# A change to a kernel

A Trainium2 kernel in raw Bass. Each change is traced through the code before it is run; then its result is given, and at the end why.

## The inputs

From the reference program:

~~~python
kernel_name = 'mk_recurrent_d2_jaxref_r8_34a7ce'
~~~

The reference program's inputs, by name, type and shape:

~~~text
L0_attn_x: float32 [4, 1024, 128]
L0_attn_k1: float32 [16, 128]
L0_attn_k2: float32 [16, 128]
L0_attn_k3: float32 [16, 128]
L0_attn_a1: float32 [16, 64, 1]
L0_attn_a2: float32 [16, 64, 1]
L0_attn_b1: float32 [16, 64, 1]
L0_attn_b2: float32 [16, 64, 1]
L0_attn_c: float32 [16, 64, 1]
L0_attn_value_weight: float32 [16, 128, 64]
L0_attn_output_weight: float32 [16, 128, 64]
L0_ffn_norm_w: float32 [128]
L0_ffn_w_macro: float32 [4, 128]
L0_ffn_w_micro: float32 [4, 2, 128]
L0_ffn_w1: float32 [8, 256, 128]
L0_ffn_w2: float32 [8, 128, 256]
L1_attn_rby: float32 [3]
L1_attn_Wq: float32 [128, 128]
L1_attn_bq: float32 [128]
L1_attn_Wk: float32 [128, 128]
L1_attn_bk: float32 [128]
L1_attn_Wv: float32 [128, 128]
L1_attn_bv: float32 [128]
L1_attn_Wo: float32 [128, 128]
L1_attn_bo: float32 [128]
L1_attn_ln_gamma: float32 [128]
L1_attn_ln_beta: float32 [128]
L1_ffn_wqkv: float32 [2, 128, 1536]
L1_ffn_q_scale: float32 [2, 64]
L1_ffn_k_scale: float32 [2, 64]
L1_ffn_wo: float32 [2, 512, 128]
L1_ffn_ln_g: float32 [2, 128]
L1_ffn_ln_b: float32 [2, 128]
L1_ffn_w1: float32 [2, 128, 682]
L1_ffn_b1: float32 [2, 682]
L1_ffn_w2: float32 [2, 341, 128]
L1_ffn_b2: float32 [2, 128]
~~~

## The kernel

This version passes the check below. Parts that the changes do not touch are left out, as marked.

~~~python
from contextlib import ExitStack
import numpy as np
import concourse.bass as bass
from concourse import mybir
from concourse.alu_op_type import AluOpType as ALU
ACT = mybir.ActivationFunctionType
F32 = mybir.dt.float32
BF16 = mybir.dt.bfloat16
I32 = mybir.dt.int32
AX = mybir.AxisListType.X
B, N, W = 4, 1024, 128
P = 128
T = N // P
HALF = 512
H0, A0 = 16, 64
NPOS = 64
HA = H0 * A0
CH = HA // P
E, F = 8, 256
NG, EPG = 4, 2
LOOPS = 2
FC = E * F // P
H1, DK = 16, 8
GH, NGRP = 4, 4
PCS = 3
PARTS_W = 24
Q_STACK = ((0, 1, 2), (3, 4), (5,))
K_STACK = ((0, 3, 5), (1, 4), (2,))
STACK = DK * 6
PIECES_M = 2
HALVES = 2 * NGRP
UNITS = HALVES * T
MPH = 32
AHEAD = MPH + 6
CATCH_UP = 8
HL, DL, WIN = 8, 64, 64
INNER = HL * DL
HID = W * 4 * 2 // 3
LAG = 4
EARLY = 1
DEPTH = 2
FU = 6
LO, HI = range(T // 2), range(T // 2, T)
HC = [(c, min(P, HID - c)) for c in range(0, HID, P)]
KEYS = 2 * WIN
TWO_PI = 2.0 * np.pi
MAGIC = 1.5 * 2.0 ** 23
RSQRT_SEED = float(0x5F3759DF)
PM = 0.1 * float(np.sin(2.0 * np.pi * 0.25))
EPS_ADAPTIVE = 0.1 * float(np.sin(2.0 * np.pi * 0.5))
ENGINES = 4
def build(nc, d, out):
    with ExitStack() as ctx:
        def sb(name, shape, dt=F32):
            return ctx.enter_context(nc.sbuf_tensor(name, shape, dt))
        def sem(name):
            return ctx.enter_context(nc.semaphore(name))
        PS = ctx.enter_context(nc.psum_tensor("PS", [P, 8, HALF], F32))
        def pair(i):
            return PS[:, i:i + 2, :].rearrange("p a n -> p (a n)")
        res = {}
        for name, shape, dt in RESIDENT:
# ... lines 63 to 84 left out
        tmp2 = sb("tmp2", [P, T, W])
        xa, s1 = s_at, zz
        xn = xn2
        xT = sb("xT", [P, N])
# ... lines 89 to 96 left out
        def take(shape, dt=F32, at=None):
            n = int(np.prod(shape))
            words = n if dt == F32 else (n + 1) // 2
            if at is None:
                at = used[0]
                used[0] += words
            assert at + words <= 22272, (shape, at, words)
            v = arena[:, at:at + words]
            if dt == BF16:
                v = v.bitcast(BF16)
            names = " ".join(f"d{i}" for i in range(len(shape)))
            return v.rearrange(f"p ({names}) -> p {names}", **{f"d{i}": s for i, s in enumerate(shape)})
        nrow = take([N])
        u_a = take([2, N])
# ... lines 111 to 125 left out
        AB = take([2, T, H0])
# ... lines 127 to 158 left out
        QS = take([NGRP, 2, N], BF16)
        KS = take([NGRP, 2, N], BF16)
        vaug = take([T, H1, 32])
        pb = take([8, N])
        qkf, qkr = [v[:].rearrange("p (q t) w -> p q (t w)", q=2) for v in (xf, tmp2)]
        qk3 = take([2, 3, N], BF16, route_end)
        on = tmp[:].rearrange("p t w -> p (t w)")
        den_t = tmp2[:].rearrange("p t w -> p (t w)")
        o_t = xT[:]
        MOVED = DK * GH * (NGRP - 1)
        tok_all = x_in[:].rearrange("p t w -> p (t w)")
        tok_o, tok_r = tok_all[:, 0:32 * T], tok_all[:, 32 * T:(32 + GH) * T]
        mxp = take([2, GH, T // 2, 2])
        mneg = take([2, MPH // 2])
        msp = take([2, PIECES_M, P], BF16)
        used[0] = 0
        kT = take([4, WIN + N])
# ... lines 176 to 184 left out
        after = used[0]
        pl = take([3, 2, 4, KEYS])
        pt = take([2, 2, 4, P])
        olT = x_in[:].rearrange("p (q c) n -> p q c n", c=4)
        part = [take([2 * INNER], F32, after + i * 2 * INNER) for i in range(4)]
        hT = take([N], F32, after + 4 * 2 * INNER)
        flat = [v[:].rearrange("p t w -> p (t w)") for v in (tmp, x_in, s_at, tmp2)]
        qk_a = flat[0:2] + part[0:3] + [xT[:]]
        qk_b = flat[2:4]
        qk_sq = [[part[3], v[:].rearrange("p t w -> p (t w)")] for v in (xf, xn2)]
        used[0] = 4 * (WIN + N)
        gl = take([2, HALF])
        hg = take([3, N])
        names = """out_gone xnT_ps xnT lg clipped ex c3 c3T_ps c3T rs den_ps ab ab3 ab3T_ps ab3T v_ps vsb x_ps cv sm bx_ps bsb ax_ps t1 ub o s_ps s
        xr xrT_ps xrT rt rt_read rt_in rt_ex up_ps hs y ym z g0 xn2
        xa xaT_ps xaT q_ps k_ps v1_ps qkf bf1 r1 bf2 bf3 vaug scr_w qs_loaded0 qs_loaded1 qs_loaded2 qs_loaded3 mx_ps mx mneg mT_ps msp m_scr m_row
        st_ps p pv on on_moved ot_ps tn ob_ps otn xab op_ps op_rd x2 s1
        sh_ps hsh0 hsh1 hcp_v hT_ps hT hT_late qkv_ps sq rotb rqe qkr kq_ps kq vl s_lps ml p_exp pn ssq ssq_ok rq0 rot vz ptd pt_ps pt o_lps olT ol_ps xf
        ffn_tile g_ps a_ps gl hg y2_ps xb gfin obuf
        cleared dve_step act_step arrive""".split()
        l0_names = names[1:names.index("xn2")]
        turn_names = ["out_gone", "cleared", "dve_step", "act_step", "arrive"]
        S = {n: sem(n) for n in names}
        go, x_loaded, out_done, xn_tiles = sem("go"), sem("x_loaded"), sem("out_done"), sem("xn_tiles")
        S0 = {n: sem(n) for n in "w_loaded k_loaded one_set one_w dve0 act0 u_ready sn p_ps p_read2".split()}
        def stepper(eng, s):
            n = [0]
            def link(ins):
                n[0] += 1
                ins.then_inc(s, 1)
                eng.wait_ge(s, n[0])
            return link
        up_ring = []
        for k in range(2 * LOOPS):
            for e in range(E):
# ... lines 220 to 225 left out
                if k == 3:
                    up_ring += [(v, 0, 0) for v in {5: ("xaT",), 6: ("q", "k"), 7: ("v",)}.get(e, ())]
        up_ring += [(v, 1, 0) for v in ("xaT", "q", "k", "v")]
        up_at = {v: i for i, v in enumerate(up_ring)}
        def up_bank(kind, k, c):
            return up_at[kind, k, c] % 4
        ring = []
        for h in range(HALVES):
            for n in range(MPH):
                ring.append(("mx", h, n))
                if n == 1 and 2 <= h:
                    ring.append(("mT", h - 1, 0))
            if h == 0 or h == HALVES - 1:
                ring.append(("mT", h, 0))
        ring_at = {v: i for i, v in enumerate(ring)}
        def ring_bank(kind, h, n):
            i = ring_at[kind, h, n]
            return i % 8 if i < MPH else 5 + i % 3
        ring_last, bank_user = [], {}
        for i, v in enumerate(ring):
            ring_last.append(bank_user.get(ring_bank(*v)))
            bank_user[ring_bank(*v)] = v
        def stack_of(v, g, r):
            return v[GH * g:GH * g + GH].rearrange("(s r) i n -> r i s n", r=2)[r]
        def hT_bank(l, i):
            return (1, 2 if l == 0 else 6)[i]
        def bc(v, shape, axis):
            return v.unsqueeze(axis).broadcast_to(shape)
        def meet(eng, b):
            eng.drain().then_inc(S["arrive"], 1)
            eng.wait_ge(go, b + 1)
        block = ctx.enter_context(nc.Block())
        @block.sync
        def _(sp):
# ... lines 260 to 265 left out
            for h in range(H1):
                sp.dma_start(d["scr_k"][h, STACK:STACK + PIECES_M], one_f[0:PIECES_M, 0]).then_inc(S0["one_w"], 16)
            sp.wait_ge(S0["one_w"], 16 * H1)
            scr_q, scr_k, scr_m = d["scr_q"], d["scr_k"], d["scr_m"]
            sp.dma_start(x_in[:], d["x"][0].rearrange("(t p) w -> p t w", p=P)).then_inc(x_loaded, 16)
            sp.sem_inc(S["out_gone"], 1)
            with sp.Fori(0, B) as b:
                x_next = d["x"][bass.ds(b + 1, 1)].rearrange("a (t p) w -> p (a t) w", p=P)
                ob_ = out[bass.ds(b, 1)].rearrange("a (t p) w -> p (a t) w", p=P)
                for hf in range(2):
                    cols = slice(HALF * hf, HALF * hf + HALF)
                    for i in ((0, 2) if hf else (0, 1, 2)):
                        for qk in range(2):
                            sp.wait_ge(S["bf%d" % (i + 1)], 2 * hf + qk + 1)
                            for slot in (K_STACK if qk else Q_STACK)[i]:
                                sp.dma_start((scr_k if qk else scr_q)[:, DK * slot:DK * slot + DK, cols],
                                             qk3[:, qk, i, cols]).then_inc(S["scr_w"], 16)
                sp.wait_ge(S["scr_w"], 16 * PARTS_W)
                def load_group(g):
                    for r in range(2 if g else 1):
                        sp.dma_start(QS[64 * r:64 * r + STACK, g], stack_of(scr_q, g, r)).then_inc(S["qs_loaded%d" % g], 16)
                        sp.dma_start(KS[64 * r:64 * r + STACK + PIECES_M, g], stack_of(scr_k, g, r))\
                            .then_inc(S["qs_loaded%d" % g], 16)
                def load_max(h):
                    g, hq = h // 2, h % 2
                    sp.wait_ge(S["msp"], h + 1)
                    if h >= 2:
                        sp.wait_ge(S["m_row"], 32 * h)
                    sp.dma_start(scr_m[h % 2].rearrange("i (r c) -> r i c", c=P), msp[0:MPH // 2, h % 2])\
                        .then_inc(S["m_scr"], 16)
                    sp.wait_ge(S["m_scr"], 16 * (h + 1))
                    rows = scr_m[h % 2].rearrange("i (s r n) -> r i s n", r=2, n=HALF)
                    for r in range(2):
                        sp.dma_start(QS[64 * r + STACK:64 * r + STACK + PIECES_M, g, :, HALF * hq:HALF * hq + HALF],
                                     rows[r]).then_inc(S["m_row"], 16)
                def move_out(g):
                    sp.wait_ge(S["on"], 2 * g + 2)
                    for j in range(GH):
                        h = GH * g + j
                        sp.dma_start(o_t[DK * h:DK * h + DK], on[32 * j:32 * j + DK]).then_inc(S["on_moved"], 16)
                        sp.dma_start(den_t[DK * h:DK * h + DK], on[32 * j + DK:32 * j + 2 * DK])\
                            .then_inc(S["on_moved"], 16)
                load_group(0)
                sp.wait_ge(S["qs_loaded0"], 16 * 4)
                load_group(1)
                for h in range(HALVES):
                    if h == HALVES - 1:
                        move_out(NGRP - 2)
                    load_max(h)
                    if h in (0, 2):
                        load_group(2 + h // 2)
                    if h >= 3 and h % 2 == 1 and h < HALVES - 1:
                        move_out((h - 3) // 2)
                for n in l0_names:
                    sp.sem_clear(S[n])
                for l in range(DEPTH):
                    for t in range(T):
                        sp.wait_ge(S["vl"], l * T + t + 1)
# ... lines 324 to 354 left out
        def _(pool):
            with pool.Fori(0, B) as b:
# ... lines 357 to 367 left out
                pool.wait_ge(S["s"], T)
                pool.memset(vaug[:, :, :, DK:32], 1.0).then_inc(S["cleared"], 1)
                for k in range(2 * LOOPS):
                    half = slice(T // 2 * (k % 2), T // 2 * (k % 2) + T // 2)
                    for e in range(E - 1):
# ... lines 373 to 377 left out
                        pool.tensor_tensor(zz[:, half], src[:, half], ym[:, m % 4], ALU.add).then_inc(S["z"], 1)
                pool.wait_ge(S["xaT_ps"], T)
                pool.tensor_tensor(s1[:], xa[:], bc(res["bo"][:], [P, T, W], 1), ALU.add).then_inc(S["xab"], 1)
                pool.wait_ge(S["on"], HALVES)
                pool.memset(kT[:, :, 0:WIN], 0.0).then_inc(S["cleared"], 1)
# ... lines 383 to 411 left out
        def _(act):
# ... lines 413 to 428 left out
            with act.Fori(0, B) as b:
# ... lines 430 to 435 left out
                def move_v(c):
                    act.wait_ge(S["v_ps"], c + 1)
                    if c >= 2:
                        act.wait_ge(S["cv"], c - 1)
                        act.wait_ge(S["ub"], c - 1)
                    act.copy(vsb[:, c % 2], pair(0)).then_inc(S["vsb"], 1)
# ... lines 442 to 463 left out
                def rows_in(hf):
                    act.wait_ge(S["xaT_ps"], 4 * hf + 4)
                    act.copy(xT[:, HALF * hf:HALF * hf + HALF], PS[:, up_bank("xaT", hf, 0), :]).then_inc(S["xaT"], 1)
                def project(hf):
                    cols = slice(HALF * hf, HALF * hf + HALF)
                    act.wait_ge(S["q_ps"], hf + 1)
                    act.activation(qkf[:, 0], PS[:, up_bank("q", hf, 0), :], ACT.Identity, bias=bqc, scale=cq)\
                        .then_inc(S["qkf"], 1)
                    act.wait_ge(S["k_ps"], hf + 1)
                    act.activation(qkf[:, 1], PS[:, up_bank("k", hf, 0), :], ACT.Identity, bias=res["bk"][:, 0:1])\
                        .then_inc(S["qkf"], 1)
                    for qk in range(2):
                        act.wait_ge(S["qkf"], 2 * hf + qk + 1)
                        act.copy(qk3[:, qk, 0, cols], qkf[:, qk]).then_inc(S["bf1"], 1)
                def second_part(hf):
                    for qk in range(2):
                        act.wait_ge(S["r1"], 2 * hf + qk + 1)
                        act.copy(qk3[:, qk, 1, HALF * hf:HALF * hf + HALF], qkr[:, qk]).then_inc(S["bf2"], 1)
                for k in range(2 * LOOPS):
                    for e in range(E):
# ... lines 484 to 505 left out
                            act.activation(tmp[:, 0:T // 2], zz[:, 0:T // 2], ACT.Silu).then_inc(S["g0"], 1)
                        if k == 3 and e == 5:
                            rows_in(0)
                        if k == 3 and e == 6:
                            project(0)
                second_part(0)
                act.wait_ge(S["z"], 4 * E)
                act.activation(tmp[:, T // 2:T], zz[:, T // 2:T], ACT.Silu).then_inc(S["g0"], 1)
                rows_in(1)
                project(1)
                second_part(1)
                for qk in range(2):
                    act.wait_ge(S["bf2"], 2 + qk + 1)
                    for slot in (K_STACK if qk else Q_STACK)[1]:
                        act.dma_start(d["scr_k" if qk else "scr_q"][:, DK * slot:DK * slot + DK, HALF:N],
                                      qk3[:, qk, 1, HALF:N]).then_inc(S["scr_w"], 16)
                act.wait_ge(S["scr_w"], 16 * PARTS_W)
                act.dma_start(QS[64:64 + STACK, 0], stack_of(d["scr_q"], 0, 1)).then_inc(S["qs_loaded0"], 16)
                act.dma_start(KS[64:64 + STACK + PIECES_M, 0], stack_of(d["scr_k"], 0, 1)).then_inc(S["qs_loaded0"], 16)
                for n in range(2 * UNITS + 3):
                    if n < 2 * UNITS:
                        act.wait_ge(S["st_ps"], n + 1)
                        if n >= 8:
                            act.wait_ge(S["pv"], n // 2 - 3)
                        act.activation(pb[:, n % 8], pair(2 * (n % 2)), ACT.Exp).then_inc(S["p"], 1)
                    if n >= 16 and n % 16 == 2:
                        h = n // 16 - 1
                        g, hq = h // 2, h % 2
                        act.wait_ge(S["pv"], T * (h + 1))
                        if g and hq == 0:
                            act.wait_ge(S["on_moved"], 128 * g)
                        act.copy(on[:, HALF * hq:HALF * hq + HALF], PS[:, 4, :]).then_inc(S["on"], 1)
                for l in range(DEPTH):
                    for i in range(2):
# ... lines 540 to 543 left out
                    def keep(t):
                        u = l * T + t
                        act.wait_ge(S["kq_ps"], 2 * u + 1)
                        act.copy(qT[:, :, P * t:P * t + P], PS[:, 6, :].rearrange("p (c n) -> p c n", c=4)).then_inc(S["kq"], 1)
                        act.wait_ge(S["kq_ps"], 2 * u + 2)
                        act.copy(kT[:, :, WIN + P * t:WIN + P * t + P],
                                 PS[:, 7, :].rearrange("p (c n) -> p c n", c=4)).then_inc(S["kq"], 1)
# ... lines 551 to 593 left out
                    def normed(i):
                        act.wait_ge(S["hT_ps"], 16 * l + 8 + 4 * i + 4)
                        act.activation(xT[:, i * HALF:i * HALF + HALF], PS[:, 1 + i, :], ACT.Identity,
                                       bias=res["ln_b"][:, l:l + 1], scale=res["ln_g"][:, l:l + 1])\
                            .then_inc(S["hT"], 1)
# ... lines 599 to 615 left out
        def _(dve):
# ... lines 617 to 623 left out
            def link(ins):
                k0[0] += 1
                ins.then_inc(S0["dve0"], 1)
                dve.wait_ge(S0["dve0"], k0[0])
# ... lines 628 to 669 left out
            for l in range(DEPTH):
                for qk in range(2):
                    if qk == 0:
                        link(dve.tensor_scalar(res["qk_scale"][:, l, 0], res["qk_scale"][:, l, 0], 8.0, None, ALU.mult))
                    link(dve.tensor_tensor(rot_c[:, l, :, qk], rot_src[:, :, 2 * qk],
                                           bc(res["qk_scale"][:, l, qk, 0], [P, T, DL], 1), ALU.mult))
                    link(dve.tensor_tensor(rot_s[:, l, :, qk], rot_src[:, :, 2 * qk + 1],
                                           bc(res["qk_scale"][:, l, qk, 1], [P, T, DL], 1), ALU.mult))
            dve.wait_ge(S0["p_ps"], 2 * CH)
            link(dve.tensor_copy(p1.rearrange("p t h -> p (t h)"), PS[:, 0, 0:T * H0]))
# ... lines 680 to 682 left out
            def rsqrt(v, y, t_, steps=3):
                link(dve.tensor_scalar(t_.bitcast(I32), v.bitcast(I32), 1, None, ALU.logical_shift_right))
                link(dve.tensor_scalar(y.bitcast(I32), t_.bitcast(I32), -1.0, RSQRT_SEED, ALU.mult, ALU.add))
                for _ in range(steps):
                    link(dve.scalar_tensor_tensor(t_, y, -0.5, y, ALU.mult, ALU.mult))
                    link(dve.tensor_tensor(t_, t_, v, ALU.mult))
                    link(dve.scalar_tensor_tensor(y, t_, 1.5, y, ALU.add, ALU.mult))
            def moments(eps, ts):
                a = slice(ts[0], ts[-1] + 1)
                for t in ts:
                    ins = dve.bn_aggr(mv[:, t], st6[:, t])
                link(ins)
                link(dve.tensor_scalar(var[:, a], mv[:, a, 1], eps, None, ALU.add))
                y, t_ = nr_y[:, a], nr_t[:, a]
                link(dve.tensor_scalar(t_.bitcast(I32), var[:, a].bitcast(I32), 1, None, ALU.logical_shift_right))
                link(dve.tensor_scalar(y.bitcast(I32), t_.bitcast(I32), -1.0, RSQRT_SEED, ALU.mult, ALU.add))
            def newton(ts):
                a = slice(ts[0], ts[-1] + 1)
                v, y, t_ = var[:, a], nr_y[:, a], nr_t[:, a]
                link(dve.scalar_tensor_tensor(t_, y, -0.5, y, ALU.mult, ALU.mult))
                link(dve.tensor_tensor(t_, t_, v, ALU.mult))
                link(dve.scalar_tensor_tensor(y, t_, 1.5, y, ALU.add, ALU.mult))
            def offsets(ts):
                a = slice(ts[0], ts[-1] + 1)
                link(dve.scalar_tensor_tensor(nmr[:, a], mv[:, a, 0], -1.0, nr_y[:, a], ALU.mult, ALU.mult))
            def norm_scales(src, eps, ts=range(T)):
                for t in ts:
                    ins = dve.bn_stats(st6[:, t], src[:, t])
                link(ins)
                moments(eps, ts)
                for _ in range(3):
                    newton(ts)
                offsets(ts)
            def norm_apply(src, dst, done, ts=range(T)):
                for t in ts:
                    dve.tensor_scalar(dst[:, t], src[:, t], nr_y[:, t:t + 1], nmr[:, t:t + 1],
                                      ALU.mult, ALU.add).then_inc(done, 1)
# ... lines 720 to 722 left out
            with dve.Fori(0, B) as b:
                link = stepper(dve, S["dve_step"])
                def rms_scales(src, dst, ts):
                    a = slice(ts[0], ts[-1] + 1)
                    for t in ts:
                        ins = dve.tensor_tensor_reduce(dst[:, t], src[:, t], src[:, t], 1.0, 0.0, ALU.mult, ALU.add,
                                                       var[:, t:t + 1])
                    link(ins)
                    link(dve.tensor_scalar(var[:, a], var[:, a], 1.0 / W, 1e-6, ALU.mult, ALU.add))
                    rsqrt(var[:, a], nr_y[:, a], nr_t[:, a])
                def rms_apply(src, dst, ts):
                    for t in ts:
                        dve.tensor_scalar(dst[:, t], src[:, t], nr_y[:, t:t + 1], None, ALU.mult).then_inc(S["xr"], 1)
                def route_read(r, a, m_ps):
                    dve.wait_ge(S["rt"], r + 1)
                    dve.tensor_copy(lr[:, a].rearrange("p t c -> p (t c)"), m_ps).then_inc(S["rt_read"], 1)
                def route_in(r, a):
                    mac, mic = lr[:, a, 0:NG], lr[:, a, NG:12].rearrange("p t (g e) -> p t g e", e=EPG)
                    emac, emic = re[:, a, 0:NG], re[:, a, NG:12].rearrange("p t (g e) -> p t g e", e=EPG)
                    nt = a.stop - a.start
                    dve.wait_ge(S["rt_read"], r + 1)
                    link(dve.tensor_reduce(rsm[:, a, 0], mac, AX, ALU.max))
                    link(dve.tensor_reduce(rsm[:, a, 1:5], mic, AX, ALU.max))
                    link(dve.tensor_tensor(emac, mac, bc(rsm[:, a, 0], [P, nt, NG], 2), ALU.subtract))
                    dve.tensor_tensor(emic, mic, bc(rsm[:, a, 1:5], [P, nt, NG, EPG], 3), ALU.subtract)\
                        .then_inc(S["rt_in"], 1)
# ... lines 749 to 762 left out
                    link(dve.tensor_tensor(c2, c2, bc(res["before"][:], sq4, 1), ALU.mult))
# ... lines 764 to 833 left out
                def last_z(k):
                    half = slice(T // 2 * (k % 2), T // 2 * (k % 2) + T // 2)
                    m = E * k + E - 1
                    dve.wait_ge(S["ym"], m + 1)
                    dve.wait_ge(S["z"], m)
                    dve.tensor_tensor(zz[:, half], zz[:, half], ym[:, m % 4], ALU.add).then_inc(S["z"], 1)
                def gate(hf):
                    half = slice(T // 2 * hf, T // 2 * hf + T // 2)
                    dve.wait_ge(S["g0"], hf + 1)
                    link(dve.tensor_tensor(tmp[:, half], tmp[:, half], s_at[:, half], ALU.mult))
                    link(dve.tensor_tensor(x1[:, half], x_in[:, half], tmp[:, half], ALU.add))
                    ts = range(T // 2 * hf, T // 2 * hf + T // 2)
                    norm_scales(x1, 1e-5, ts)
                    norm_apply(x1, xn2, S["xn2"], ts)
                def placed(hf):
                    half = slice(T // 2 * hf, T // 2 * hf + T // 2)
                    dve.wait_ge(S["xn2"], T // 2 * (hf + 1))
                    dve.tensor_tensor(xa[:, half], xn2[:, half], pe_tok[:, half], ALU.add).then_inc(S["xa"], 1)
                def values_in(hf):
                    dve.wait_ge(S["v1_ps"], hf + 1)
                    dve.wait_ge(S["cleared"], 1)
                    dve.tensor_tensor(vaug[:, 4 * hf:4 * hf + 4, :, 0:DK],
                                      PS[:, up_bank("v", hf, 0), :].rearrange("p (t h c) -> p t h c", t=4, c=DK),
                                      bc(res["bv"].rearrange("p (h c) -> p h c", c=DK), [P, 4, H1, DK], 1), ALU.add)\
                        .then_inc(S["vaug"], 1)
                def rest(hf):
                    for qk in range(2):
                        dve.wait_ge(S["bf1"], 2 * hf + qk + 1)
                        dve.tensor_tensor(qkr[:, qk], qkf[:, qk], qk3[:, qk, 0, HALF * hf:HALF * hf + HALF], ALU.subtract)\
                            .then_inc(S["r1"], 1)
                def third(hf):
                    cols = slice(HALF * hf, HALF * hf + HALF)
                    for qk in range(2):
                        dve.wait_ge(S["bf2"], 2 * hf + qk + 1)
                        dve.tensor_tensor(qk3[:, qk, 2, cols], qkr[:, qk], qk3[:, qk, 1, cols], ALU.subtract)\
                            .then_inc(S["bf3"], 1)
                for k in range(2 * LOOPS):
                    for e in range(E):
# ... lines 872 to 883 left out
                            ts = range(T // 2 * nh, T // 2 * nh + T // 2)
                            nx = slice(ts[0], ts[-1] + 1)
                            if e == 0:
                                dve.wait_ge(S["z"], E * k)
                                dve.wait_ge(S["out_gone"], 1)
                                rms_scales(zz, tmp2, ts)
                                rms_apply(zz, tmp2, ts)
                            if e == 4:
                                route_read(k, nx, PS[:, up_bank("rt", k + 1, 0), 0:T // 2 * 12])
                                route_in(k, nx)
                            if e == 5:
                                route_out(k, nx)
                        if k == 3 and e == 2:
                            gate(0)
                            placed(0)
                values_in(0)
                rest(0)
                last_z(3)
                third(0)
                gate(1)
                placed(1)
                rest(1)
                values_in(1)
                third(1)
                def max_rows(h):
                    rows = slice(0, MPH // 2)
                    dve.wait_ge(S["mT_ps"], h + 1)
                    if h >= 2:
                        dve.wait_ge(S["m_scr"], 16 * (h - 1))
                    m_ps = PS[rows, ring_bank("mT", h, 0), 0:P]
                    link(dve.tensor_copy(msp[rows, h % 2, 0], m_ps))
                    dve.tensor_tensor(msp[rows, h % 2, 1], m_ps, msp[rows, h % 2, 0], ALU.subtract)\
                        .then_inc(S["msp"], 1)
                for h in range(HALVES):
                    for n in range(MPH):
                        t, hf, j = n // 8, n // 2 % 2, n // 4 % 2 * 2 + n % 2
                        dve.wait_ge(S["mx_ps"], h * MPH + n + 1)
                        dve.tensor_reduce(mxp[:, h % 2, j, t, hf:hf + 1], PS[:, ring_bank("mx", h, n), :], AX, ALU.max)\
                            .then_inc(S["mx"], 1)
                        if n == 2 and h >= 2:
                            max_rows(h - 1)
                    dve.wait_ge(S["mx"], (h + 1) * MPH)
                    link(dve.tensor_reduce(mneg[:, h % 2], mxp[:, h % 2].rearrange("p j t f -> p (j t) f"),
                                           AX, ALU.max))
                    dve.tensor_scalar(mneg[:, h % 2], mneg[:, h % 2], -1.0, None, ALU.mult).then_inc(S["mneg"], 1)
                    if h == 0 or h == HALVES - 1:
                        max_rows(h)
                dve.wait_ge(S["msp"], HALVES)
                def token_norm(i):
                    dve.wait_ge(S["ot_ps"], i + 1)
                    v = PS[:, 6 + i, :].rearrange("p (q c) -> p q c", c=32)
                    half = T // 2 * GH
                    r = tok_r[:, half * i:half * i + half]
                    o = tok_o[:, half * DK * i:half * DK * (i + 1)].rearrange("p (q d) -> p q d", d=DK)
                    link(dve.reciprocal(r, v[:, :, DK]))
                    dve.scalar_tensor_tensor(o, v[:, :, 0:DK], ofac, bc(r, [P, half, DK], 2), ALU.mult, ALU.mult)\
                        .then_inc(S["tn"], 1)
                def rows_back(i):
                    dve.wait_ge(S["ob_ps"], i + 1)
                    dve.tensor_copy(o_t[MOVED:P, HALF * i:HALF * i + HALF], PS[MOVED:P, 6 + i, :]).then_inc(S["otn"], 1)
# ... lines 944 to 950 left out
                def shifted_half(l, i):
                    if i == 0:
                        dve.memset(hT[64:P, 0:1], 0.0).then_inc(S["hT_late"], 1)
                    dve.wait_ge(S["hT_ps"], 16 * l + 4 * i + 4)
                    n = HALF - i
                    dve.tensor_copy(hT[64:P, HALF * i + 1:HALF * i + 1 + n], PS[64:P, hT_bank(l, i), 0:n])\
                        .then_inc(S["hT_late"], 1)
# ... lines 958 to 961 left out
                def take_sum():
                    dve.wait_ge(S["op_ps"], 1)
                    v = s1.rearrange("p t w -> p (t w)")
                    dve.tensor_tensor(v, pair(6), v, ALU.add).then_inc(S["op_rd"], 1)
                for l in range(DEPTH):
# ... lines 967 to 985 left out
                    def inverse(k):
                        y, v, w = rq[:, k:k + 2], ssq[:, k:k + 2], rqt[:, k:k + 2]
                        dve.wait_ge(S["rq0"], (l * T + k) // 2 + 1)
                        link(dve.reciprocal(y, w))
                        link(dve.scalar_tensor_tensor(w, y, -0.5, y, ALU.mult, ALU.mult))
                        link(dve.tensor_tensor(w, w, v, ALU.mult))
                        dve.scalar_tensor_tensor(y, w, 1.5, y, ALU.add, ALU.mult).then_inc(S["rqe"], 2)
# ... lines 993 to 1012 left out
                    def own_half(t):
                        dve.wait_ge(S["xf"], 2 * T * l + t + 1)
                        dve.tensor_copy(tmp[:, t, 0:64], xf[:, t, 0:64]).then_inc(S["hcp_v"], 1)
                    def late_stats(t):
                        if t < T - 2:
                            dve.wait_ge(S["hsh%d" % (t % 2)], 32 * (l * (T // 2 - 1) + t // 2 + 1))
                            dve.wait_ge(S["hcp_v"], (T + 1) * l + t + 1)
                        else:
                            dve.wait_ge(S["hcp_v"], (T + 1) * (l + 1))
                        return dve.bn_stats(st6[:, t], tmp[:, t])
                    for u in range(T + 6):
                        n = T * l + u
# ... lines 1025 to 1077 left out
                    def gated(v):
                        n = FU * l + v
                        i, hf = v % 3, v // 3
                        m = HC[i][1]
                        dve.wait_ge(S["gl"], n + 1)
                        dve.wait_ge(S["a_ps"], n + 1)
                        dve.scalar_tensor_tensor(hg[0:m, i, HALF * hf:HALF * hf + HALF], PS[0:m, 5 + n % 2, :],
                                                 res["b1a"][0:m, l * 3 + i:l * 3 + i + 1], gl[0:m, n % 2], ALU.add, ALU.mult)\
                            .then_inc(S["hg"], 1)
                    def last_add(i):
                        dve.wait_ge(S["y2_ps"], 2 * l + i + 1)
                        v = tmp2[:, 4 * i:4 * i + 4].rearrange("p t w -> p (t w)")
                        o = xf[:, 4 * i:4 * i + 4].rearrange("p t w -> p (t w)")
                        dve.tensor_tensor(o, v, PS[:, 7 * i, :], ALU.add).then_inc(S["xf"], T // 2)
# ... lines 1092 to 1135 left out
        def _(pe):
            def mm(o, w, v, start=True, stop=True, **kw):
                return pe.matmul(o, w, v, start=start, stop=stop, **kw)
            pe.wait_ge(S0["w_loaded"], 16 * len(RESIDENT))
            for i in range(2):
# ... lines 1141 to 1148 left out
            def transposes(src, bank, ready, done, base=0, ts=range(T)):
                for t in ts:
                    if ready:
                        pe.wait_ge(S[ready], base + t + 1)
                    pe.transpose(PS[:, bank + (t - ts[0]) // 4, P * (t % 4):P * (t % 4) + P], src[:, t], ident[:])\
                        .then_inc(S[done], 1)
            with pe.Fori(0, B) as b:
# ... lines 1156 to 1162 left out
                def values(c):
                    if c:
                        pe.wait_ge(S["vsb"], c)
                    for hf in range(2):
                        ins = mm(PS[:, hf, :], res["vw"][:, P * c:P * c + P], xT[:, HALF * hf:HALF * hf + HALF])
                    ins.then_inc(S["v_ps"], 1)
                def spread(bank, at, v, c, done):
                    for hf in range(2):
                        ins = mm(PS[:, bank + hf, :], pick[at:at + PCS * H0, P * c:P * c + P],
                                 v[at:at + PCS * H0, HALF * hf:HALF * hf + HALF], tile_position=(at, 0))
                    ins.then_inc(S[done], 1)
# ... lines 1174 to 1193 left out
                def out_product(c):
                    pe.wait_ge(S["o"], c + 1)
                    for t in range(T):
                        ins = mm(PS[:, 6 + t // 4, W * (t % 4):W * (t % 4) + W], oT[:, c % 2, P * t:P * t + P],
                                 res["wo0"][:, c], start=(c == 0 and t % 4 == 0), stop=(c == CH - 1),
                                 skip_group_check=True)
                    ins.then_inc(S["s_ps"], 1)
# ... lines 1201 to 1218 left out
                def up_free(i):
                    if i >= 4:
# ... lines 1221 to 1225 left out
                        elif kind == "rt":
                            pe.wait_ge(S["rt_read"], k)
                        elif kind == "xaT":
                            pe.wait_ge(S["xaT"], k + 1)
                        elif kind == "v":
                            pe.wait_ge(S["vaug"], k + 1)
                        else:
                            pe.wait_ge(S["qkf"], 2 * k + (2 if kind == "k" else 1))
                def up(k, c):
                    hf = k % 2
                    up_free(up_at["up", k, c])
                    src = xr0T if k < 2 else xT
                    mm(PS[:, up_bank("up", k, c), :], res["w1e"][:, P * c:P * c + P],
                       src[:, HALF * hf:HALF * hf + HALF]).then_inc(S["up_ps"], 1)
                def rows_of(hf):
                    up_free(up_at["xaT", hf, 0])
                    pe.wait_ge(S["xa"], hf + 1)
                    for t in range(4):
                        pe.transpose(PS[:, up_bank("xaT", hf, 0), P * t:P * t + P], xa[:, 4 * hf + t], ident[:])\
                            .then_inc(S["xaT_ps"], 1)
                def project(hf):
                    pe.wait_ge(S["xaT"], hf + 1)
                    for kind, w in (("q", res["wq"]), ("k", res["wk"])):
                        up_free(up_at[kind, hf, 0])
                        mm(PS[:, up_bank(kind, hf, 0), :], w[:], xT[:, HALF * hf:HALF * hf + HALF])\
                            .then_inc(S[kind + "_ps"], 1)
                def values_of(hf):
                    up_free(up_at["v", hf, 0])
                    for t in range(4):
                        ins = mm(PS[:, up_bank("v", hf, 0), W * t:W * t + W],
                                 xT[:, HALF * hf + P * t:HALF * hf + P * t + P], res["wv"][:])
                    ins.then_inc(S["v1_ps"], 1)
                def down(k, e):
                    m = E * k + e
# ... lines 1260 to 1308 left out
                project(1)
                values_of(1)
                pe.wait_ge(S["vaug"], 2)
                pe.wait_ge(S["qkf"], 4)
                def ring_free(i):
                    if ring_last[i]:
                        kind, h, n = ring_last[i]
                        if kind == "mx":
                            pe.wait_ge(S["mx"], MPH * h + n + 1)
                        else:
                            pe.wait_ge(S["msp"], h + 1)
                def maxima(lo, hi):
                    for m in range(lo, min(hi, MPH * HALVES), 2):
                        h, n = m // MPH, m % MPH
                        g, hq = h // 2, h % 2
                        t, hf, s = n // 8, n // 2 % 2, n // 4 % 2
                        if n == 0 and hq == 0:
                            pe.wait_ge(S["qs_loaded%d" % g], 16 * 4)
                        for r in range(2):
                            ring_free(ring_at["mx", h, n + r])
                        q0 = HALF * hq + P * t
                        for r in range(2):
                            rows = slice(64 * r, 64 * r + STACK)
                            mm(PS[:, ring_bank("mx", h, n + r), :], QS[rows, g, s, q0:q0 + P],
                               KS[rows, g, s, HALF * hf:HALF * hf + HALF], tile_position=(64 * r, 0))\
                                .then_inc(S["mx_ps"], 1)
                        for k in (h - 1, h):
                            if ring_at.get(("mT", k, 0)) == ring_at["mx", h, n + 1] + 1:
                                ring_free(ring_at["mT", k, 0])
                                pe.wait_ge(S["mneg"], k + 1)
                                pe.transpose(PS[0:MPH // 2, ring_bank("mT", k, 0), 0:P], mneg[:, k % 2], ident[:])\
                                    .then_inc(S["mT_ps"], 1)
                def ahead(n):
                    return AHEAD + 2 * n + min(2 * (n // 3), CATCH_UP)
                def to_tokens(i):
                    pe.wait_ge(S["on"], HALVES - 1 + i)
                    if i == 0:
                        pe.wait_ge(S["mx"], MPH * HALVES)
                        pe.wait_ge(S["msp"], HALVES)
                    for t in range(4 * i, 4 * i + 4):
                        ins = pe.transpose(PS[:, 6 + i, P * (t % 4):P * (t % 4) + P], on[:, P * t:P * t + P], ident[:])
                    ins.then_inc(S["ot_ps"], 1)
                def to_rows(i):
                    pe.wait_ge(S["tn"], i + 1)
                    for t in range(4 * i, 4 * i + 4):
                        ins = mm(PS[MOVED:P, 6 + i, P * (t % 4):P * (t % 4) + P], tok_o[:, 32 * t:32 * t + 32], ident[:],
                                 tile_position=(0, MOVED))
                    ins.then_inc(S["ob_ps"], 1)
                maxima(0, ahead(0))
                for n in range(2 * UNITS + 3):
                    if n < 2 * UNITS:
                        u, st = n // 2, n % 2
                        h, kt = u // T, u % T
                        g, hq = h // 2, h % 2
                        maxima(ahead(n), ahead(n + 1))
                        if n % 16 == 0:
                            pe.wait_ge(S["m_row"], 32 * (h + 1))
                        if n >= 2:
                            pe.wait_ge(S["p"], n - 1)
                        for r in range(2):
                            rows = slice(64 * r, 64 * r + STACK + PIECES_M)
                            ins = mm(PS[:, 2 * (n % 2) + r, :], KS[rows, g, st, P * kt:P * kt + P],
                                     QS[rows, g, st, HALF * hq:HALF * hq + HALF], tile_position=(64 * r, 0))
                        ins.then_inc(S["st_ps"], 1)
                    if n == 2 * UNITS - 12:
# ... lines 1374 to 1376 left out
                    if n >= 3:
# ... lines 1378 to 1383 left out
                        for j in range(GH):
                            c = HALF * (j % 2) + HALF // 2 * i
                            ins = mm(PS[32 * j:32 * j + 32, 4, HALF // 2 * i:HALF // 2 * i + HALF // 2],
                                     vaug[:, k, GH * (h // 2) + j], pb[:, (2 * u + j // 2) % 8, c:c + HALF // 2],
                                     start=(k == 0 and i == 0), stop=(k == T - 1), tile_position=(0, 32 * j),
                                     skip_group_check=True)
# ... lines 1390 to 1392 left out
                def out_products():
                    pe.wait_ge(S["otn"], 3)
                    for t in range(T):
                        ins = mm(PS[:, 6 + t // 4, W * (t % 4):W * (t % 4) + W], o_t[:, P * t:P * t + P], res["wo1"][:])
                    ins.then_inc(S["op_ps"], 1)
                for l in range(DEPTH):
# ... lines 1399 to 1405 left out
                    def qkv(t):
                        u = l * T + t
                        if t >= 2:
                            pe.wait_ge(S["vl"], u - 1)
                        w = res["wqkv"][:, l]
                        for i, bank in enumerate((2 * (t % 2), 2 * (t % 2) + 1, 4 + t % 2)):
                            ins = mm(PS[:, bank, :], hT[:, P * t:P * t + P], w[:, HALF * i:HALF * i + HALF])
                        ins.then_inc(S["qkv_ps"], 1)
                    def kq(t):
                        u = l * T + t
                        for i in range(2):
                            pe.wait_ge(S["qkr" if i else "rot"], u + 1)
                            if u:
                                pe.wait_ge(S["kq"], 2 * u - 1 + i)
                            for c in range(4):
                                ins = pe.transpose(PS[:, 6 + i, P * c:P * c + P],
                                                   qk_a[t % 6][:, HALF * i + P * c:HALF * i + P * c + P], ident[:])
                            ins.then_inc(S["kq_ps"], 1)
# ... lines 1424 to 1509 left out
                    def last_shift(t, o):
                        mm(PS[:, 0, o:o + 64], shift[:], xf[:, t, 64:W], stop=False)
                        return mm(PS[:, 0, o:o + 64], shift_in[:], xf[:, t - 1, 64:W], start=False)
                    pe.wait_ge(S["xf"], (2 * l + 1) * T - 1)
                    last_shift(T - 2, 0)
# ... lines 1515 to 1517 left out
                    def first(v):
                        n = FU * l + v
                        hf = v // 3
                        c, m = HC[v % 3]
                        for part, bank, done, read in ((HID, 3, "g_ps", "gl"), (0, 5, "a_ps", "hg")):
                            if n >= 2:
                                pe.wait_ge(S[read], n - 1)
                            mm(PS[0:m, bank + n % 2, :], res["wf1"][:, l, part + c:part + c + m],
                               xT[:, HALF * hf:HALF * hf + HALF]).then_inc(S[done], 1)
                    def second(v):
                        k, hf = v % 3, v // 3
                        pe.wait_ge(S["hg"], FU * l + v + 1)
                        m = HC[k][1]
                        for t in (HI if hf else LO):
                            ins = mm(PS[:, 7 * hf, W * (t % 4):W * (t % 4) + W], hg[0:m, k, P * t:P * t + P],
                                     res["wf2"][0:m, l, k], start=(k == 0 and t % 4 == 0), stop=(k == 2),
                                     skip_group_check=True)
                        if k == 2:
                            ins.then_inc(S["y2_ps"], 1)
# ... lines 1537 to 1555 left out
RESIDENT = [
# ... lines 1557 to 1607 left out
    def rows(v):
        return np.broadcast_to(np.asarray(v)[None], (P,) + np.asarray(v).shape).copy()
    def chunks(v, n):
        return np.ascontiguousarray(v.reshape((n, P) + v.shape[1:]).swapaxes(0, 1))
# ... lines 1612 to 1649 left out
def kernel(**inputs):
# ... lines 1651 to 1654 left out
    for name, v in {**constants(), **layouts(inputs)}.items():
        arrays[f"in_{name}"] = v
        d[name] = nc.dram_tensor(f"in_{name}", v.shape, mybir.dt.from_np(v.dtype), kind="ExternalInput").ap()
    d["scr_q"] = nc.dram_tensor("scr_q", (H1, STACK, N), BF16, kind="Internal").ap()
    d["scr_k"] = nc.dram_tensor("scr_k", (H1, STACK + PIECES_M, N), BF16, kind="Internal").ap()
    d["scr_m"] = nc.dram_tensor("scr_m", (2, PIECES_M, GH * HALF), BF16, kind="Internal").ap()
    out = nc.dram_tensor("out_x", (B, N, W), F32, kind="ExternalOutput").ap()
# ... lines 1662 to 1665 left out
~~~

## The check

Each version is built for the chip and then run in the instruction-level simulator with its race detector on. The run must end, and the outputs must be finite and agree with the reference within bounds. A version can fail by a data race, a semaphore race, a deadlock, NaN or inf, wrong values, a read of memory that it has not written, or a refusal by the build. The simulator fills memory that was never written with NaN and refuses most reads of bytes that still belong to an earlier tile.

## Change 1, to the kernel above

~~~diff
--- before.py
+++ after.py
@@ -23,7 +23,7 @@
 H1, DK = 16, 8
 GH, NGRP = 4, 4
 PCS = 3
-PARTS_W = 24
+PARTS_W = 12
 Q_STACK = ((0, 1, 2), (3, 4), (5,))
 K_STACK = ((0, 3, 5), (1, 4), (2,))
 STACK = DK * 6
@@ -197,7 +197,7 @@
         hg = take([3, N])
         names = """out_gone xnT_ps xnT lg clipped ex c3 c3T_ps c3T rs den_ps ab ab3 ab3T_ps ab3T v_ps vsb x_ps cv sm bx_ps bsb ax_ps t1 ub o s_ps s
         xr xrT_ps xrT rt rt_read rt_in rt_ex up_ps hs y ym z g0 xn2
-        xa xaT_ps xaT q_ps k_ps v1_ps qkf bf1 r1 bf2 bf3 vaug scr_w qs_loaded0 qs_loaded1 qs_loaded2 qs_loaded3 mx_ps mx mneg mT_ps msp m_scr m_row
+        xa xaT_ps xaT q_ps k_ps v1_ps qkf bf1 r1 bf2 bf3 vaug scr_w0 scr_w1 qs_early qs_loaded0 qs_loaded1 qs_loaded2 qs_loaded3 mx_ps mx mneg mT_ps msp m_scr m_row
         st_ps p pv on on_moved ot_ps tn ob_ps otn xab op_ps op_rd x2 s1
         sh_ps hsh0 hsh1 hcp_v hT_ps hT hT_late qkv_ps sq rotb rqe qkr kq_ps kq vl s_lps ml p_exp pn ssq ssq_ok rq0 rot vz ptd pt_ps pt o_lps olT ol_ps xf
         ffn_tile g_ps a_ps gl hg y2_ps xb gfin obuf
@@ -238,6 +238,10 @@
             if h == 0 or h == HALVES - 1:
                 ring.append(("mT", h, 0))
         ring_at = {v: i for i, v in enumerate(ring)}
+        def max_of(h, n):
+            if h == 0:
+                return n // 4 % 4, n // 16, n // 2 % 2
+            return n // 8, n // 2 % 2, n // 4 % 2
         def ring_bank(kind, h, n):
             i = ring_at[kind, h, n]
             return i % 8 if i < MPH else 5 + i % 3
@@ -279,10 +283,18 @@
                             sp.wait_ge(S["bf%d" % (i + 1)], 2 * hf + qk + 1)
                             for slot in (K_STACK if qk else Q_STACK)[i]:
                                 sp.dma_start((scr_k if qk else scr_q)[:, DK * slot:DK * slot + DK, cols],
-                                             qk3[:, qk, i, cols]).then_inc(S["scr_w"], 16)
-                sp.wait_ge(S["scr_w"], 16 * PARTS_W)
+                                             qk3[:, qk, i, cols]).then_inc(S["scr_w%d" % hf], 16)
+                    if hf == 0:
+                        sp.wait_ge(S["scr_w0"], 16 * PARTS_W)
+                        sp.wait_ge(S["z"], 4 * E)
+                        for r in range(2):
+                            sp.dma_start(QS[64 * r:64 * r + STACK, 0, :, cols], stack_of(scr_q, 0, r)[:, :, cols])\
+                                .then_inc(S["qs_early"], 16)
+                            sp.dma_start(KS[64 * r:64 * r + STACK + PIECES_M, 0, :, cols],
+                                         stack_of(scr_k, 0, r)[:, :, cols]).then_inc(S["qs_early"], 16)
+                sp.wait_ge(S["scr_w1"], 16 * PARTS_W)
                 def load_group(g):
-                    for r in range(2 if g else 1):
+                    for r in range(2):
                         sp.dma_start(QS[64 * r:64 * r + STACK, g], stack_of(scr_q, g, r)).then_inc(S["qs_loaded%d" % g], 16)
                         sp.dma_start(KS[64 * r:64 * r + STACK + PIECES_M, g], stack_of(scr_k, g, r))\
                             .then_inc(S["qs_loaded%d" % g], 16)
@@ -305,7 +317,9 @@
                         sp.dma_start(o_t[DK * h:DK * h + DK], on[32 * j:32 * j + DK]).then_inc(S["on_moved"], 16)
                         sp.dma_start(den_t[DK * h:DK * h + DK], on[32 * j + DK:32 * j + 2 * DK])\
                             .then_inc(S["on_moved"], 16)
-                load_group(0)
+                sp.dma_start(QS[0:STACK, 0, :, HALF:N], stack_of(scr_q, 0, 0)[:, :, HALF:N]).then_inc(S["qs_loaded0"], 16)
+                sp.dma_start(KS[0:STACK + PIECES_M, 0, :, HALF:N], stack_of(scr_k, 0, 0)[:, :, HALF:N])\
+                    .then_inc(S["qs_loaded0"], 16)
                 sp.wait_ge(S["qs_loaded0"], 16 * 4)
                 load_group(1)
                 for h in range(HALVES):
@@ -518,10 +532,12 @@
                     act.wait_ge(S["bf2"], 2 + qk + 1)
                     for slot in (K_STACK if qk else Q_STACK)[1]:
                         act.dma_start(d["scr_k" if qk else "scr_q"][:, DK * slot:DK * slot + DK, HALF:N],
-                                      qk3[:, qk, 1, HALF:N]).then_inc(S["scr_w"], 16)
-                act.wait_ge(S["scr_w"], 16 * PARTS_W)
-                act.dma_start(QS[64:64 + STACK, 0], stack_of(d["scr_q"], 0, 1)).then_inc(S["qs_loaded0"], 16)
-                act.dma_start(KS[64:64 + STACK + PIECES_M, 0], stack_of(d["scr_k"], 0, 1)).then_inc(S["qs_loaded0"], 16)
+                                      qk3[:, qk, 1, HALF:N]).then_inc(S["scr_w1"], 16)
+                act.wait_ge(S["scr_w1"], 16 * PARTS_W)
+                act.dma_start(QS[64:64 + STACK, 0, :, HALF:N], stack_of(d["scr_q"], 0, 1)[:, :, HALF:N])\
+                    .then_inc(S["qs_loaded0"], 16)
+                act.dma_start(KS[64:64 + STACK + PIECES_M, 0, :, HALF:N], stack_of(d["scr_k"], 0, 1)[:, :, HALF:N])\
+                    .then_inc(S["qs_loaded0"], 16)
                 for n in range(2 * UNITS + 3):
                     if n < 2 * UNITS:
                         act.wait_ge(S["st_ps"], n + 1)
@@ -896,12 +912,13 @@
                         if k == 3 and e == 2:
                             gate(0)
                             placed(0)
-                values_in(0)
-                rest(0)
+                        if k == 3 and e == E - 2:
+                            rest(0)
                 last_z(3)
                 third(0)
                 gate(1)
                 placed(1)
+                values_in(0)
                 rest(1)
                 values_in(1)
                 third(1)
@@ -916,7 +933,8 @@
                         .then_inc(S["msp"], 1)
                 for h in range(HALVES):
                     for n in range(MPH):
-                        t, hf, j = n // 8, n // 2 % 2, n // 4 % 2 * 2 + n % 2
+                        t, hf, s = max_of(h, n)
+                        j = 2 * s + n % 2
                         dve.wait_ge(S["mx_ps"], h * MPH + n + 1)
                         dve.tensor_reduce(mxp[:, h % 2, j, t, hf:hf + 1], PS[:, ring_bank("mx", h, n), :], AX, ALU.max)\
                             .then_inc(S["mx"], 1)
@@ -1321,8 +1339,12 @@
                     for m in range(lo, min(hi, MPH * HALVES), 2):
                         h, n = m // MPH, m % MPH
                         g, hq = h // 2, h % 2
-                        t, hf, s = n // 8, n // 2 % 2, n // 4 % 2
-                        if n == 0 and hq == 0:
+                        t, hf, s = max_of(h, n)
+                        if h == 0 and n == 0:
+                            pe.wait_ge(S["qs_early"], 16 * 4)
+                        if h == 0 and n == MPH // 2:
+                            pe.wait_ge(S["qs_loaded0"], 16 * 4)
+                        if n == 0 and hq == 0 and h:
                             pe.wait_ge(S["qs_loaded%d" % g], 16 * 4)
                         for r in range(2):
                             ring_free(ring_at["mx", h, n + r])
~~~

### Trace

1. The hunks, in order.
- `PARTS_W` goes from 24 to 12.
- Semaphore `scr_w` becomes `scr_w0` and `scr_w1`, and `qs_early` is added.
- `max_of(h, n)` gives (t, hf, s) for a maximum.
- SP: part stores count per half. After half 0 it waits on `scr_w0` and `z`, then loads columns 0:512 of group 0 into QS and KS. `load_group` always covers both r.
- SP: `load_group(0)` becomes two loads of columns 512:1024, r=0.
- ACT: its half-1 stores count in `scr_w1`, and its r=1 loads take columns 512:1024.
- DVE: `rest(0)` moves to k=3, e=6, and `values_in(0)` moves behind `placed(1)`.
- DVE: the maxima index comes from `max_of`.
- PE: the same index, with waits on `qs_early` at n=0 and `qs_loaded0` at n=16 of h=0.

2. Counts of stores. Half 0 on SP: i=0,1,2 for q gives 3+2+1=6 slots, and k gives 3+2+1=6, so 12 DMAs and `scr_w0` = 192 = `16 * PARTS_W`. Half 1 on SP has i=0 and 2: 4 for q and 4 for k, so 8; ACT's i=1 adds 2+2=4. `scr_w1` reaches 192. SP and ACT both wait for the full 192, and no partial value is used. The Trainium skill says that only the full 16 per DMA means landed data; these waits keep to it.

3. Counts of loads. `qs_early`: two r, two tensors, 64 in all, and PE waits for 64. `qs_loaded0`: SP two and ACT two, again 64. SP waits for 64 before `load_group(1)`, and PE waits for 64 at n=16. No wait asks for more than is produced.

4. Are the new operands legal and of equal shape? `stack_of(scr_q, 0, r)` has dims (i, s, n) = (48, 2, 1024); sliced it is (48, 2, 512), matching `QS[64 * r:64 * r + STACK, 0, :, cols]`. KS has 50 rows on both sides. Partitions come from dim 0 only, and the last dim is a contiguous 1024 bytes. These are DRAM-to-SBUF loads on SP or ACT, same dtype, no cast.

5. Does the early load read DRAM before its writer? Columns 0:512 of `scr_q` and `scr_k` rows 0–47 come from the half-0 stores, all landed at `scr_w0` 192. Rows 48–49 of `scr_k` hold ones, written before the loop and waited on by `one_w`. The half-1 stores running later touch columns 512:1024, so they are disjoint.

6. Does the maxima order match on both engines? h=0: n=0 gives t=0, hf=0, s=0; n=2 gives s=1; n=14 gives t=3, hf=0, s=1; n=16 gives t=0, hf=1, s=0; n=31 gives t=3, hf=1, s=1, r=1. The 32 values cover 4 t, 2 hf, 2 s and 2 r once each. DVE's `j = 2 * s + n % 2` is the old j. PE uses q0 = P*t ≤ 384 and K columns `HALF * hf`. For n<16 it touches only columns 0:512 of both, which `qs_early` covers. From n=16 it needs K columns 512:1024, covered by the `qs_loaded0` wait. m steps by 2 from 0, so n=16 is hit exactly, inside `maxima(0, 38)`. h=1 reads Q columns 512:1024, after that same wait. For h≥2 the second branch equals the removed formula, and `n == 0 and hq == 0 and h` keeps the group waits. Ring banks depend on n only, so PSUM placement is untouched.

7. Do the late loads collide with PE's early reads? They write columns 512:1024 of both s; PE's n<16 reads stop at 511. Bytes are disjoint. The kernel's own `load_max(1)` writes upper columns of rows 48–49 in the same pattern.

8. Is the group-0 region of QS and KS free when SP writes it early? The arena is shared with the expert stage. SP waits `z` ≥ 32 = 4*E. The 32nd increment is `last_z(3)`, which itself waits for `ym` 32 and `z` 31, so every `ym` tile and whatever fed it has been read. What runs after that includes `gate(1)`, `placed(1)`, `values_in`, `rest`, `third` and the second `project`. Their printed buffers include tmp, zz, s_at, xn2, xT, tmp2, xf and x_in, outside this arena allocation, plus x1, pe_tok, vaug and `qk3`. `qk3` is still live, being at `route_end`. Its 3072 words cannot overlap vaug, which `values_in(0)` writes while `qk3` is in use. Whether it touches words of QS or KS group 0 is decided in left-out lines (the value of `route_end` and of `used[0]` before QS); nothing printed shows an overlap. This stays open.

9. Is `z` cleared under SP's new wait? `z` lies before `xn2` in `names`, so it is in `l0_names`, and SP clears it after its HALVES loop, behind its own wait in program order. The clears of the new names are in left-out lines.

10. Does `rest(0)` at e=6 deadlock? It waits `bf1` 1 and 2, from ACT's `project(0)` at k=3, e=6, which needs `q_ps` and `k_ps`. PE's `project(0)` needs `xaT` from ACT at e=5, which follows `placed(0)` at DVE e=2. ACT's e=6 does not print a need for DVE's e=7 work. The placing on PE and the e=6 bodies are left out; the ring puts q and k at e=6, before v at e=7, which fits. `rest(0)` writes tmp2, whose rows PE transposed for earlier routing; PE matmuls complete in program order, by the Trainium skill, so `q_ps` comes after those reads.

11. Does the later `values_in(0)` block PE? The v bank is next taken four ring entries on: xaT1, q1, k1, v1. Only v1 waits `vaug` ≥ 1. `rows_of(1)` waits `xa` ≥ 2, from `placed(1)`, and `gate(1)` needs `g0` 2 from ACT after `z` 32; none of that needs `vaug`. `values_in(0)` then precedes `values_in(1)`, so `vaug` reaches 1 before v1 needs it. PE waits `vaug` 2 before maxima, as before.

12. Does SP's stop between the halves close a cycle? `scr_w0` needs `third(0)`, which follows `last_z(3)` and ACT's `second_part(0)`; that needs `r1` from `rest(0)`. None waits for SP's half-1 stores. ACT waits `scr_w1` only after issuing its own four stores. No cycle.

13. Weighing: counts, coverage, order and indices all close. The riskiest access is the early write of QS and KS over the expert stage's arena, closed for the tiles behind `ym` by `sp.wait_ge(S["z"], 4 * E)`; the place of `qk3` is the remaining doubt, with a race as its form. The forecast is a pass.

Verdict before the run: it passes the check (chance of passing: 74 in 100).

### Result

The version passed the check. It also gave the right result on a Trainium2 chip.

## Why change 1 passed

A near version failed with a semaphore race:

~~~text
SemaphoreRace: Activation (I-1087) increments semaphore 154:scr_w from 240 to 256 and is not ordered after SP (I-138)'s wait for it >= 192, which can be met by SP (I-120) (incremented it to 16), SP (I-121) (incremented it to 32), SP (I-122) (incremented it to 48), SP (I-124) (incremented it to 64), SP (I-125) (incremented it to 80), SP (I-126) (incremented it to 96), SP (I-128) (incremented it to 112), SP (I-129) (incremented it to 128), SP (I-131) (incremented it to 144), SP (I-132) (incremented it to 160), SP (I-134) (incremented it to 176), SP (I-136) (incremented it to 192) and also by SP (I-121) (incremented it to 32), SP (I-122) (incremented it to 48), SP (I-124) (incremented it to 64) [cut]
~~~

From that version to this one:

~~~diff
--- before.py
+++ after.py
@@ -24,5 +24,5 @@
 GH, NGRP = 4, 4
 PCS = 3
-PARTS_W = 24
+PARTS_W = 12
 Q_STACK = ((0, 1, 2), (3, 4), (5,))
 K_STACK = ((0, 3, 5), (1, 4), (2,))
@@ -198,5 +198,5 @@
         names = """out_gone xnT_ps xnT lg clipped ex c3 c3T_ps c3T rs den_ps ab ab3 ab3T_ps ab3T v_ps vsb x_ps cv sm bx_ps bsb ax_ps t1 ub o s_ps s
         xr xrT_ps xrT rt rt_read rt_in rt_ex up_ps hs y ym z g0 xn2
-        xa xaT_ps xaT q_ps k_ps v1_ps qkf bf1 r1 bf2 bf3 vaug scr_w qs_early qs_loaded0 qs_loaded1 qs_loaded2 qs_loaded3 mx_ps mx mneg mT_ps msp m_scr m_row
+        xa xaT_ps xaT q_ps k_ps v1_ps qkf bf1 r1 bf2 bf3 vaug scr_w0 scr_w1 qs_early qs_loaded0 qs_loaded1 qs_loaded2 qs_loaded3 mx_ps mx mneg mT_ps msp m_scr m_row
         st_ps p pv on on_moved ot_ps tn ob_ps otn xab op_ps op_rd x2 s1
         sh_ps hsh0 hsh1 hcp_v hT_ps hT hT_late qkv_ps sq rotb rqe qkr kq_ps kq vl s_lps ml p_exp pn ssq ssq_ok rq0 rot vz ptd pt_ps pt o_lps olT ol_ps xf
@@ -284,7 +284,7 @@
                             for slot in (K_STACK if qk else Q_STACK)[i]:
                                 sp.dma_start((scr_k if qk else scr_q)[:, DK * slot:DK * slot + DK, cols],
-                                             qk3[:, qk, i, cols]).then_inc(S["scr_w"], 16)
+                                             qk3[:, qk, i, cols]).then_inc(S["scr_w%d" % hf], 16)
                     if hf == 0:
-                        sp.wait_ge(S["scr_w"], 16 * PARTS_W // 2)
+                        sp.wait_ge(S["scr_w0"], 16 * PARTS_W)
                         sp.wait_ge(S["z"], 4 * E)
                         for r in range(2):
@@ -293,5 +293,5 @@
                             sp.dma_start(KS[64 * r:64 * r + STACK + PIECES_M, 0, :, cols],
                                          stack_of(scr_k, 0, r)[:, :, cols]).then_inc(S["qs_early"], 16)
-                sp.wait_ge(S["scr_w"], 16 * PARTS_W)
+                sp.wait_ge(S["scr_w1"], 16 * PARTS_W)
                 def load_group(g):
                     for r in range(2):
@@ -533,6 +533,6 @@
                     for slot in (K_STACK if qk else Q_STACK)[1]:
                         act.dma_start(d["scr_k" if qk else "scr_q"][:, DK * slot:DK * slot + DK, HALF:N],
-                                      qk3[:, qk, 1, HALF:N]).then_inc(S["scr_w"], 16)
-                act.wait_ge(S["scr_w"], 16 * PARTS_W)
+                                      qk3[:, qk, 1, HALF:N]).then_inc(S["scr_w1"], 16)
+                act.wait_ge(S["scr_w1"], 16 * PARTS_W)
                 act.dma_start(QS[64:64 + STACK, 0, :, HALF:N], stack_of(d["scr_q"], 0, 1)[:, :, HALF:N])\
                     .then_inc(S["qs_loaded0"], 16)
~~~

The easiest break is SP's read of half-0 columns from `scr_q` and `scr_k` while a half-0 store is in flight. SP starts those loads after `sp.wait_ge(S["scr_w0"], 16 * PARTS_W)`. Only SP's twelve half-0 stores increment `scr_w0`, and 12 x 16 = 192, so the wait needs every one of them.

In the near version those stores, SP's half-1 stores and ACT's four half-1 stores all incremented `scr_w`, and SP waited for `16 * PARTS_W // 2`, which is 192 of 384. The message names Activation (I-1087), unordered after SP (I-138)'s wait for >= 192. ACT's half-1 increments could take the place of a half-0 one, so the count did not say which stores had landed. The rule is the message's, and the Trainium skill's DMA page warns likewise about DMAs in flight that share a semaphore.

Now `.then_inc(S["scr_w%d" % hf], 16)` separates the halves. `scr_w1` still has two issuers, SP with eight stores and ACT with four, but both engines wait for its full 192, which no subset can reach.

The early overwrite of QS and KS waits for `z` 32, which follows the last `ym` addition.

The trace in hindsight. The forecast was right. Step 2 decided it: 12 stores fill `scr_w0`, 8 + 4 fill `scr_w1`, and only full counts are waited for.

False: step 6, "Ring banks depend on n only"; `ring_bank` uses `ring_at[kind, h, n]`, so kind and h count too. Placement is still unchanged, because the diff leaves the ring and `ring_bank` alone.

Step 8 left `route_end` and the place of QS open, and its claim that `qk3` "cannot overlap vaug" was inferred. The pass shows no conflict that the check found there. Step 9 left the clears of the new names unseen, and step 10 rested partly on unprinted PE placement; the run ended without deadlock or reported semaphore race.

To carry over. When a wait is moved to part of a batch of DMAs, check that no later DMA, from any engine, can increment the same semaphore unless it is ordered after that wait or after the increments that the wait counts; a full count is safe where the same number as a partial count is not.
